# A change to a kernel

A Trainium2 kernel in raw Bass. Each change is traced through the code before it is run; then its result is given, and at the end why.

## The inputs

From the reference program:

~~~python
kernel_name = 'mk_decoder_preln_d1_seqx_r2_945b1c'
~~~

The reference program's inputs, by name, type and shape:

~~~text
x: float32 [4, 1024, 512]
ctx_1024: float32 [4, 64, 512]
mask_Bx1xSxS2_ik1: int32 [4, 1, 1024, 64]
L0_attn_W_qkv: float32 [512, 1536]
L0_attn_W_out: float32 [512, 512]
L0_attn_b_out: float32 [512]
L0_xattn_Wq: float32 [512, 512]
L0_xattn_bq: float32 [512]
L0_xattn_Wk: float32 [512, 512]
L0_xattn_bk: float32 [512]
L0_xattn_Wv: float32 [512, 512]
L0_xattn_bv: float32 [512]
L0_xattn_Wo: float32 [512, 512]
L0_ffn_w1: float32 [512, 2048]
L0_ffn_b1: float32 [2048]
L0_ffn_w2: float32 [2048, 512]
L0_ffn_b2: float32 [512]
~~~

## The kernel

This version passes the check below. Parts that the changes do not touch are left out, as marked.

~~~python
import concourse.bass as bass
from concourse import mybir
from contextlib import ExitStack
P = 128
BATCH, SEQ, E = 4, 1024, 512
EC = E // P
TILE = 512
NB = TILE // P
TILES = BATCH * SEQ // TILE
TILES_PER_BATCH = SEQ // TILE
KEYS = 64
HEADS, HEAD_DIM = 16, 32
# ... lines 13 to 29 left out
LN3_BANK = (7, 5, 6, 4)
def decoder_layer_program(nc, x, ctxT, mask, wqkvT, woutT, b_out, xwqT, bq, xwkT, bk, xwvT, bv, xwoT,
                          w1, b1, w2, b2, out):
    fp32, fp32r, i32 = mybir.dt.float32, mybir.dt.float32r, mybir.dt.int32
    ALU, ACT, AX = mybir.AluOpType, mybir.ActivationFunctionType, mybir.AxisListType
    def product(pe, out_ap, lhs, rhs, start, stop):
        pe.matmul(out_ap, lhs[1], rhs[0], start=start, stop=False)
        pe.matmul(out_ap, lhs[0], rhs[1], start=False, stop=False)
        return pe.matmul(out_ap, lhs[0], rhs[0], start=False, stop=stop)
    def f(ap):
        return ap.bitcast(fp32)
    def cols(n, width=P):
        return slice(n * width, (n + 1) * width)
    x_blocks = x.rearrange("b (n p) e -> (b n) p e", p=P)
    out_blocks = out.rearrange("b (n p) e -> (b n) p e", p=P)
    x2_dram = nc.dram_tensor("x2_dram", (TILES * NB, P, E), fp32).ap()
    keys_dram = nc.dram_tensor("keys_dram", (BATCH, P, EC * KEYS), fp32).ap()
    values_dram = nc.dram_tensor("values_dram", (BATCH, P, E), fp32).ap()
    whole = ExitStack()
    with whole:
        def names(stack):
            def sb(name, shape, dt=fp32):
                return stack.enter_context(nc.sbuf_tensor(name, shape, dt))
            def pair(name, shape):
                return sb(name + "_hi", shape, fp32r), sb(name + "_lo", shape, fp32r)
            def sem(name):
                return stack.enter_context(nc.semaphore(name))
            return sb, pair, sem
        def at(hl, *index):
            return tuple(part[(slice(None),) + index] for part in hl)
        sb, pair, sem = names(whole)
        bank = [whole.enter_context(nc.psum_tensor(f"bank{i}", [P, TILE], fp32)) for i in range(8)]
        ident = sb("ident", [P, P])
        resid = sb("resid", [P, 2, NB, E])
        zn = sb("zn", [P, NB, E])
        zT_parts = sb("zT", [P, 2, EC, TILE], fp32r)
# ... lines 66 to 72 stand in the diff
        minus_half = sb("minus_half", [P, NB])
        x_loaded = [sem(f"x_loaded{i}") for i in range(NB)]
        x2_stored = [sem(f"x2_stored{i}") for i in range(NB)]
        x2_loaded = [sem(f"x2_loaded{i}") for i in range(NB)]
        w1_loaded = [sem(f"w1_loaded{i}") for i in range(STAGES)]
        w2_loaded = [sem(f"w2_loaded{i}") for i in range(STAGES)]
        ln1, ln2, ln3 = (tuple(sem(f"{n}_{what}") for what in ("stats", "mv", "ve", "rstd", "ready"))
                         for n in ("ln1", "ln2", "ln3"))
        z1_ready, z2_ready, z3_ready = ln1[4], ln2[4], ln3[4]
        z1T_done, z1T_hi, z1T_lo = sem("z1T_done"), sem("z1T_hi"), sem("z1T_lo")
        z2T_done, z2T_hi, z2T_lo = sem("z2T_done"), sem("z2T_hi"), sem("z2T_lo")
        z3T_done, z3T_hi, z3T_lo = sem("z3T_done"), sem("z3T_hi"), sem("z3T_lo")
        filled = sem("filled")
        def chunks(ap):
            return ap.rearrange("p (c t) -> p c t", c=EC)
        def norm_stats(dve, rows_of, mv, ln, t):
            for i in range(NB):
                dve.bn_stats(stats[:, i, :], rows_of(i)).then_inc(ln[0], 1)
            dve.wait_ge(ln[0], NB * (t + 1))
            dve.nop(nofuse=True)
            for i in range(NB):
                dve.bn_aggr(mv[:, i, :], stats[:, i, :]).then_inc(ln[1], 1)
        def norm_rstd(pool, mv, ve, rstd, ln, t):
            pool.wait_ge(ln[1], NB * (t + 1))
            pool.nop(nofuse=True)
            pool.tensor_scalar(ve[:, :], mv[:, :, 1], LN_EPS, None, ALU.add).then_inc(ln[2], 1)
            pool.wait_ge(ln[2], t + 1)
            pool.tensor_tensor(rstd[:, :], ve[:, :], minus_half[:, :], ALU.pow).then_inc(ln[3], 1)
        def norm_rows(dve, rows_of, mv, rstd, ln, t):
            dve.wait_ge(ln[3], t + 1)
            for i in range(NB):
                dve.tensor_scalar(zn[:, i, :], rows_of(i), mv[:, i, 0:1], rstd[:, i:i + 1],
                                  ALU.subtract, ALU.mult).then_inc(ln[4], 1)
        def transposed_rows(pe, ready, t, i, to_bank, done):
            pe.wait_ge(ready, NB * t + i + 1)
            for c in range(EC):
                last = pe.transpose(bank[to_bank][:, cols(c)], zn[:, i, cols(c)], ident[:, :])
            last.then_inc(done, 1)
        def transpose_high(act, i, from_bank, done, made, t):
            act.wait_ge(done, NB * t + i + 1)
            act.activation(zT[0][:, :, cols(i)], chunks(bank[from_bank][:, :]), ACT.Copy).then_inc(made, 1)
        def transpose_low(dve, i, from_bank, hi_made, made, t):
            dve.wait_ge(hi_made, NB * t + i + 1)
            dve.tensor_tensor(zT[1][:, :, cols(i)], chunks(bank[from_bank][:, :]), f(zT[0][:, :, cols(i)]),
                              ALU.subtract).then_inc(made, 1)
        def transposed_chunks(pe, t, first_bank):
            pe.wait_ge(z1_ready, NB * (t + 1))
            for c in range(EC):
                for i in range(NB):
                    last = pe.transpose(bank[first_bank + c][:, cols(i)], zn[:, i, cols(c)], ident[:, :])
                last.then_inc(z1T_done, 1)
        def chunk_high(act, t, c, first_bank):
            act.wait_ge(z1T_done, EC * t + c + 1)
            act.activation(zT[0][:, c, :], bank[first_bank + c][:, :], ACT.Copy).then_inc(z1T_hi, 1)
        def chunk_low(dve, t, c, first_bank):
            dve.wait_ge(z1T_hi, EC * t + c + 1)
            dve.tensor_tensor(zT[1][:, c, :], bank[first_bank + c][:, :], f(zT[0][:, c, :]), ALU.subtract
                              ).then_inc(z1T_lo, 1)
        def load_ff_weights(sp, c):
            s = c % STAGES
            sp.dma_start(w1_raw[:, s, :, :], w1[:, cols(c)].rearrange("(c p) n -> p c n", p=P)
                         ).then_inc(w1_loaded[s], 16)
            sp.dma_start(w2_raw[:, s, :], w2[cols(c), :]).then_inc(w2_loaded[s], 16)
        def load_x2(sp, t, slot, i):
            sp.dma_start(resid[:, slot, i, :], x2_dram[t * NB + i, :, :]).then_inc(x2_loaded[i], 16)
        layer = ExitStack()
        with layer:
            sb, pair, sem = names(layer)
            wqk = pair("wqk", [P, EC, E])
            wvo = pair("wvo", [P, EC, E])
            wq = pair("wq", [P, EC, E])
            wo = pair("wo", [P, EC, E])
            x_in = sb("x_in", [P, NB, E])
            bq_col = sb("bq_col", [P, EC])
            bout_row = sb("bout_row", [P, E])
            causal = sb("causal", [P, P])
            kb_hi, kb_lo = sb("kb_hi", [P, PAIRS, P], fp32r), sb("kb_lo", [P, EC, P], fp32r)
            vb = pair("vb", [P, PAIRS, P])
# ... lines 151 to 156 stand in the diff
                RAWS, PARTS = 2 * NB, 8
                part = pair("part", [P, PARTS, E])
                ctx_raw = sb("ctx_raw", [P, EC, BATCH, KEYS])
                ctx2 = pair("ctx2", [P, EC, BATCH, 2, KEYS])
                keysT = sb("keysT", [P, BATCH, EC, KEYS])
                values = sb("values", [P, BATCH, E])
                bk_col = sb("bk_col", [P, EC])
                bv_row = sb("bv_row", [P, E])
                raw_loaded = [sem(f"raw_loaded{i}") for i in range(RAWS)]
                ctx_loaded, bias_loaded = sem("ctx_loaded"), sem("bias_loaded")
                split_hi, split_lo, split_lo_pool = sem("split_hi"), sem("split_lo"), sem("split_lo_pool")
                ctx_hi, ctx_lo = sem("ctx_hi"), sem("ctx_lo")
                shaped, part_used = sem("shaped"), sem("part_used")
                wqk_done, wvo_done, keys_done, values_done = (
                    sem("wqk_done"), sem("wvo_done"), sem("keys_done"), sem("values_done"))
                wqk_hi, wqk_lo, wvo_hi, wvo_lo = sem("wqk_hi"), sem("wqk_lo"), sem("wvo_hi"), sem("wvo_lo")
                keys_out, values_out = sem("keys_out"), sem("values_out")
                def raw(n):
                    return resid[:, n % RAWS // NB, n % NB, :]
                CHUNKS = [wqkvT[h * E + c * P:h * E + (c + 1) * P, :] for c in range(EC) for h in (0, 1)]
                for c in range(EC):
                    CHUNKS += [wqkvT[2 * E + c * P:2 * E + (c + 1) * P, :], woutT[cols(c), :]]
                CHUNKS += [w[cols(c), :] for w in (xwkT, xwvT, xwqT, xwoT) for c in range(EC)]
                FOLDED = 24
                TARGET = [at(part, n % PARTS) for n in range(FOLDED)]
                TARGET += [at(w, c) for w in (wq, wo) for c in range(EC)]
                with nc.Block() as block:
                    @block.sync
                    def _(sp):
                        for n, w in enumerate(CHUNKS):
                            if n >= RAWS:
                                sp.wait_ge(split_lo, n - RAWS + 1)
                            sp.dma_start(raw(n), w).then_inc(raw_loaded[n % RAWS], 16)
                            if n == RAWS - 1:
                                sp.dma_start(ctx_raw[:, :, :, :], ctxT.rearrange("(c p) b k -> p c b k", p=P)
                                             ).then_inc(ctx_loaded, 16)
# ... lines 193 to 220 left out
                                           ).then_inc(ctx_hi, 1)
                        for n in range(8, 16):
                            split_high(n)
                        evacuate_high(wqk, 0, wqk_done, wqk_hi)
                        for n in range(16, 24):
                            split_high(n)
                        evacuate_high(wvo, 4, wvo_done, wvo_hi)
                        for n in range(24, 32):
                            split_high(n)
                        act.wait_ge(bias_loaded, 64)
                        act.wait_ge(keys_done, 1)
                        for m in range(EC):
                            act.activation(keysT[:, :, m, :], bank[m][:, 0:BATCH * KEYS].rearrange(
                                "p (b k) -> p b k", b=BATCH), ACT.Identity, bias=bk_col[:, m:m + 1]
                                ).then_inc(keys_out, 1)
                        for c in range(EC):
                            chunk_high(act, 0, c, 0)
                    @block.vector
                    def _(dve):
                        def split_low(n):
                            dve.wait_ge(split_hi, n + 1)
                            dve.tensor_tensor(TARGET[n][1], raw(n), f(TARGET[n][0]), ALU.subtract
                                              ).then_inc(split_lo, 1)
                        def evacuate_low(hl, banks, hi, made):
                            for m in range(EC):
                                dve.wait_ge(hi, m + 1)
                                dve.tensor_tensor(hl[1][:, m, :], bank[banks + m][:, :], f(hl[0][:, m, :]),
                                                  ALU.subtract).then_inc(made, 1)
                        for n in range(8):
                            split_low(n)
                        for d in range(2):
                            dve.wait_ge(ctx_hi, d + 1)
                            dve.tensor_tensor(ctx2[1][:, :, :, d, :], ctx_raw[:, :, :, :],
                                              f(ctx2[0][:, :, :, d, :]), ALU.subtract).then_inc(ctx_lo, 1)
                        for n in range(8, 16):
                            split_low(n)
                        evacuate_low(wqk, 0, wqk_hi, wqk_lo)
# ... lines 258 to 266 stand in the diff
                        for b in range(BATCH):
                            dve.tensor_tensor(values[:, b, :], bank[4 + b][:, :], bv_row[:, :], ALU.add
                                              ).then_inc(values_out, 1)
                        for c in range(EC):
                            chunk_low(dve, 0, c, 0)
                    @block.gpsimd
                    def _(pool):
                        pool.memset(ident[:, :], 0.0).then_inc(filled, 1)
                        pool.memset(causal[:, :], 0.0).then_inc(filled, 1)
                        pool.memset(minus_half[:, :], -0.5).then_inc(filled, 1)
                        for part_ in (kb_hi, kb_lo, *vb):
                            pool.memset(f(part_[:, :, :]), 0.0).then_inc(filled, 1)
                        pool.wait_ge(filled, 7)
                        pool.affine_select(out=ident[:, :], in_=ident[:, :], compare_op=ALU.not_equal, fill=1.0,
                                           base=0, pattern=[[-1, P]], channel_multiplier=1).then_inc(shaped, 1)
                        pool.affine_select(out=causal[:, :], in_=causal[:, :], compare_op=ALU.is_ge, fill=MASKED,
                                           base=0, pattern=[[-1, P]], channel_multiplier=1).then_inc(shaped, 1)
                        norm_rstd(pool, mv1, ve1, rstd1, ln1, 0)
                        for n in range(FOLDED, len(CHUNKS)):
                            pool.wait_ge(split_hi, n + 1)
                            pool.tensor_tensor(TARGET[n][1], raw(n), f(TARGET[n][0]), ALU.subtract
                                               ).then_inc(split_lo_pool, 1)
                        pool.wait_ge(shaped, 2)
                        pool.wait_ge(split_lo_pool, len(CHUNKS) - FOLDED)
                    @block.tensor
                    def _(pe):
                        def fold(first_chunk, banks, done):
                            for c in range(EC):
                                n = first_chunk + 2 * c
                                pe.wait_ge(split_lo, n + 2)
                                for m in range(EC):
                                    last = product(pe, bank[banks + m][:, :], at(part, n % PARTS, cols(m)),
                                                   at(part, (n + 1) % PARTS), c == 0, c == EC - 1)
                                last.then_inc(part_used if c < EC - 1 else done, 1)
                                if c == EC - 1:
                                    pe.wait_ge(done, 1)
# ... lines 303 to 324 left out
            with both:
                sb, pair, sem = names(both)
# ... lines 327 to 330 left out
                act_in = sb("act_in", [P, 3, TILE])
                mask_i = sb("mask_i", [P, TILE], i32)
                mask_f = f(mask_i[:, :])
                keys_now = sb("keys_now", [P, EC, KEYS])
                values_now = sb("values_now", [P, E])
                prob = sb("prob", [P, NB, P])
                probT = pair("probT", [P, TILE])
                nmax, nbias = sb("nmax", [P, NB]), sb("nbias", [P, NB])
                sums, den, rden = sb("sums", [P, NB]), sb("den", [P, NB]), sb("rden", [P, NB])
# ... lines 340 to 344 left out
                y_lo, v_lo, pT_lo, q_lo, o_lo = sem("y_lo"), sem("v_lo"), sem("pT_lo"), sem("q_lo"), sem("o_lo")
# ... lines 346 to 367 left out
                def pipeline(engine, step, peeled=0):
                    step(0, None, 0)
                    step(1, 0, 1)
                    with engine.Fori(0, (TILES - 2 - peeled) // 2) as n:
                        for u in range(2):
                            step(2 * n + u + 2, 2 * n + u + 1, u)
                    for t in range(TILES - peeled, TILES):
                        step(t, t - 1, t % 2)
                    step(None, TILES - 1, 0)
                def first(t):
                    return isinstance(t, int) and t == 0
                with nc.Block() as block:
                    @block.sync
                    def _(sp):
# ... lines 382 to 393 left out
                        def step(a, b, par):
# ... lines 395 to 402 left out
                            elif isinstance(a, int) and a == TILES - 1:
                                for i in range(NB):
                                    sp.wait_ge(x1_ready, NB * a + i + 1)
                                    sp.dma_start(x_in[:, i, :], x2_dram[i, :, :]).then_inc(x_loaded[i], 16)
# ... lines 407 to 417 left out
                    def _(pool):
# ... lines 419 to 422 left out
                        def step(a, b, par):
                            if a is not None and not first(a):
                                norm_rstd(pool, mv1, ve1, rstd1, ln1, a)
                            if a is None:
                                norm_rstd(pool, mv3, ve3, rstd3, ln3, 0)
# ... lines 428 to 430 left out
                            if a is not None:
                                pool.wait_ge(z1_ready, NB * (a + 1))
                                for i in range(NB):
                                    pool.tensor_tensor(x_in[:, i, :], x_in[:, i, :], bout_row[:, :], ALU.add
# ... lines 435 to 442 left out
                    def _(act):
# ... lines 444 to 446 left out
                        def v_high(a, i):
                            act.wait_ge(v_done, NB * a + i + 1)
                            act.activation(yv[0][:, i, :], bank[VALUE_BANK[i]][:, :], ACT.Copy).then_inc(v_hi, 1)
# ... lines 450 to 457 left out
                        def step(a, b, par):
                            if b is not None:
                                act.wait_ge(kv_loaded, 32 * (b + 1))
                                for hi, source in SECOND + [(hi, source) for (hi, _), source in BLOCKS]:
                                    act.activation(hi, source, ACT.Copy).then_inc(kv_hi, 1)
                                for m in range(EC):
                                    act.wait_ge(q_done, EC * b + m + 1)
                                    for n, r in enumerate(HALVES):
                                        act.activation(qo[n][r, m, :], bank[m][r, :], ACT.Identity,
                                                       bias=bq_col[r, m:m + 1]).then_inc(q_hi, 1)
                            if a is not None and not first(a):
                                for c in range(EC):
                                    chunk_high(act, a, c, 4)
                            if b is not None:
                                for j in range(4):
                                    silu(b, j)
                            if a is not None:
                                for m in range(EC):
                                    y_high(a, m)
                                act.wait_ge(s1_bias, a + 1)
                                for i in range(NB):
                                    act.activation(prob[:, i, :], prob[:, i, :], ACT.Exp, bias=nbias[:, i:i + 1],
                                                   scale=SELF_SCALE, accum_out=sums[:, i:i + 1]
                                                   ).then_inc(s1_exp, 1)
                                v_high(a, 0)
                                v_high(a, 1)
                            if b is not None:
                                if a is None:
                                    for i in range(NB):
                                        transpose_high(act, i, FIRST_BANK[i], z3T_done, z3T_hi, 0)
                                o_high(b, 0)
                                o_high(b, 1)
                                silu(b, 4)
                                silu(b, 5)
                            if a is not None:
                                act.wait_ge(pT_done, a + 1)
# ... lines 494 to 502 stand in the diff
                                o_high(b, 3)
                            if a is not None:
                                for i in range(NB):
                                    transpose_high(act, i, BLOCK_BANK[i], z2T_done, z2T_hi, a)
                        act.wait_ge(kv_stored, 32)
                        pipeline(act, step)
                    @block.vector
                    def _(dve):
                        def low(hl, m, from_bank, hi_made, made, value):
                            dve.wait_ge(hi_made, value)
                            dve.tensor_tensor(hl[1][:, m, :], bank[from_bank][:, :], f(hl[0][:, m, :]),
                                              ALU.subtract).then_inc(made, 1)
                        def v_low(a, i):
                            low(yv, i, VALUE_BANK[i], v_hi, v_lo, NB * a + i + 1)
                        def o_low(b, m):
                            low(qo, m, OUT_BANK[m], o_hi, o_lo, EC * b + m + 1)
                        def q_low(b, m):
                            for n, r in enumerate(HALVES):
                                dve.wait_ge(q_hi, 2 * (EC * b + m) + n + 1)
                                dve.scalar_tensor_tensor(qo[n][HALVES[1 - n], m, :], bank[m][r, :],
                                                         bq_col[r, m:m + 1], f(qo[n][r, m, :]), ALU.add,
                                                         ALU.subtract).then_inc(q_lo, 1)
                        def mask_scores(b, j):
                            dve.wait_ge(s2_done, PAIRS * b + j + 1)
                            if j >= 3:
                                dve.wait_ge(attn_lo, PAIRS * b + j - 2)
                            dve.scalar_tensor_tensor(act_in[:, j % 3, :], bank[SCORE_BANK[j]][:, :], CROSS_SCALE,
                                                     mask_f[:, :], ALU.mult, ALU.mult).then_inc(s2_masked, 1)
# ... lines 531 to 545 stand in the diff
                                                  ).then_inc(mask_ready, 1)
                                dve.wait_ge(kv_hi, len(SECOND + BLOCKS) * (b + 1))
                                for (hi, lo), source in BLOCKS:
                                    dve.tensor_tensor(lo, source, f(hi), ALU.subtract).then_inc(kv_ready, 1)
                            if a is not None and not first(a):
                                dve.wait_ge(z2T_done, NB * a)
                                norm_rows(dve, lambda i: x_in[:, i, :], mv1, rstd1, ln1, a)
                            if a is None:
                                dve.wait_ge(z2T_done, NB * TILES)
                                norm_rows(dve, lambda i: x_in[:, i, :], mv3, rstd3, ln3, 0)
                            if b is not None:
                                for m in range(EC):
                                    q_low(b, m)
                            if a is not None and not first(a):
                                for c in range(EC):
                                    chunk_low(dve, a, c, 4)
                            if b is not None:
                                dve.wait_ge(mask_ready, b + 1)
                                for j in range(4):
                                    mask_scores(b, j)
                            if a is not None:
                                for m in range(EC):
                                    low(yv, m, 4 + m, y_hi, y_lo, EC * a + m + 1)
                                for i in range(NB):
                                    if i % 2 == 0:
                                        dve.wait_ge(s1_done, 2 * a + i // 2 + 1)
                                    dve.tensor_tensor(prob[:, i, :], self_scores(i, 0), causal[:, :], ALU.add
                                                      ).then_inc(s1_large, 1)
                                for i in range(NB):
                                    dve.wait_ge(s1_large, NB * a + i + 1)
                                    dve.tensor_tensor(prob[:, i, :], self_scores(i, 1), prob[:, i, :], ALU.add
                                                      ).then_inc(s1_masked, 1)
                                dve.wait_ge(s1_masked, NB * (a + 1))
                                dve.reduce_max(nmax[:, :], prob[:, :, :], AX.X, negate=True).then_inc(s1_max, 1)
# ... lines 580 to 587 stand in the diff
                                dve.reciprocal(rden[:, :], den[:, :]).then_inc(s1_rden, 1)
                                dve.wait_ge(s1_rden, a + 1)
                                for i in range(NB):
                                    dve.tensor_scalar(prob[:, i, :], prob[:, i, :], rden[:, i:i + 1], None, ALU.mult
                                                      ).then_inc(prob_ready, 1)
# ... lines 593 to 601 stand in the diff
                                dve.wait_ge(pT_hi, a + 1)
                                dve.tensor_tensor(probT[1][:, :], bank[1][:, :], f(probT[0][:, :]), ALU.subtract
                                                  ).then_inc(pT_lo, 1)
                            if b is not None:
                                mask_scores(b, 7)
                            if a is not None:
                                v_low(a, 2)
                                v_low(a, 3)
                                dve.wait_ge(x_biased, NB * (a + 1))
                                for i in range(NB):
                                    dve.wait_ge(pv_done, NB * a + i + 1)
                                    if b is not None and not first(b):
                                        dve.wait_ge(x2_stored[i], 16 * b)
                                    dve.tensor_tensor(x1_rows(i, par), bank[BLOCK_BANK[i]][:, :], x_in[:, i, :],
                                                      ALU.add).then_inc(x1_ready, 1)
# ... lines 617 to 629 stand in the diff
                                o_low(b, 3)
                            def second_residual(i):
                                dve.wait_ge(proj_done, NB * b + i + 1)
# ... lines 633 to 640 stand in the diff
                            if b is not None:
                                second_residual(3)
                        dve.wait_ge(kv_stored, 32)
                        pipeline(dve, step)
                    @block.tensor
                    def _(pe):
                        def project(to_bank, lhs, rhs, done):
                            for c in range(EC):
                                last = product(pe, bank[to_bank][:, :], lhs(c), rhs(c), c == 0, c == EC - 1)
                            last.then_inc(done, 1)
                        def value_rows(i):
                            project(VALUE_BANK[i], lambda c: at(zT, c, cols(i)), lambda c: at(wvo, c), v_done)
                        def cross_scores(m):
                            for n, r in enumerate(HALVES):
                                pe.matmul(bank[SCORE_BANK[2 * m + n]][:, :], kb_lo[r, m, :], qo[n][r, m, :],
                                          start=True, stop=False)
                            for n in range(2):
                                pe.matmul(bank[SCORE_BANK[2 * m + n]][:, :], kb_hi[:, 2 * m + n, :],
                                          qo[n][:, m, :], start=False, stop=True).then_inc(s2_done, 1)
                        def cross_output(b, m):
                            pe.wait_ge(attn_lo, PAIRS * b + 2 * m + 2)
                            for n in range(2):
                                j = 2 * m + n
                                last = product(pe, bank[OUT_BANK[m]][:, :], at(vb, j), at(attn, j % 4),
                                               n == 0, n == 1)
                            last.then_inc(o_done, 1)
                        def output_rows(b, i):
                            for c in range(EC):
                                if i == 0 and c > 0:
                                    pe.wait_ge(o_lo, EC * b + c + 1)
                                last = product(pe, bank[PROJ_BANK[i]][:, :], at(qo, c, cols(i)), at(wo, c),
                                               c == 0, c == EC - 1)
                            last.then_inc(proj_done, 1)
                        def step(a, b, par):
                            if b is not None:
                                pe.wait_ge(z2T_lo, NB * (b + 1))
                                for m in range(EC):
                                    if m == 1 and not first(b):
                                        pe.wait_ge(x2_ready, NB * b)
                                    project(m, lambda c: at(wq, c, cols(m)), lambda c: at(zT, c), q_done)
                            if a is not None and not first(a):
# ... lines 682 to 687 left out
                            if a is not None:
                                for m, c in [(m, 0) for m in range(EC)] + [(m, c) for m in range(EC)
                                                                           for c in range(1, EC)]:
                                    if c == 0:
                                        pe.wait_ge(z1T_lo, EC * a + m + 1)
                                    last = product(pe, bank[4 + m][:, :], at(wqk, c, cols(m)), at(zT, c),
                                                   c == 0, c == EC - 1)
                                    if c == EC - 1:
                                        last.then_inc(y_done, 1)
                                if b is not None:
                                    pe.wait_ge(s2_masked, PAIRS * b + 4)
                                value_rows(0)
                                pe.wait_ge(y_lo, EC * (a + 1))
                                for i in range(NB):
                                    for c in range(EC):
                                        pe.matmul(self_scores(i, slice(None)), yv[0][:, c, cols(i)],
                                                  zT_parts[:, :, c, cols(i)], start=c == 0, stop=False)
                                        last = pe.matmul(self_scores(i, 1), yv[1][:, c, cols(i)],
                                                         zT[0][:, c, cols(i)], start=False, stop=c == EC - 1)
                                    if i % 2 == 1:
                                        last.then_inc(s1_done, 1)
                                value_rows(1)
                            else:
                                for i in range(NB):
                                    transposed_rows(pe, z3_ready, 0, i, FIRST_BANK[i], z3T_done)
                                pe.wait_ge(s2_masked, PAIRS * b + 4)
                            if b is not None:
                                if a is None:
                                    pe.wait_ge(z3T_lo, NB)
                                cross_output(b, 0)
                                cross_output(b, 1)
                                cross_scores(2)
                                if a is not None:
                                    pe.wait_ge(s1_masked, NB * (a + 1))
                                cross_scores(3)
                            if b is None:
                                value_rows(2)
# ... lines 725 to 744 stand in the diff
                                cross_output(b, 2)
                                cross_output(b, 3)
                                for i in range(3):
                                    output_rows(b, i)
                            if a is not None:
                                for i in range(NB):
                                    transposed_rows(pe, z2_ready, a, i, BLOCK_BANK[i], z2T_done)
                            if b is not None:
                                output_rows(b, 3)
                        pipeline(pe, step)
        feed = ExitStack()
        with feed:
            sb, pair, sem = names(feed)
            w1p = pair("w1p", [P, EC, FF])
            w2p = pair("w2p", [P, FC, E])
            b1_col = sb("b1_col", [P, FC])
            b2_row = sb("b2_row", [P, E])
            hid = pair("hid", [P, 4, TILE])
            gelu_out = sb("gelu_out", [P, 2, TILE])
            out_stored = [sem(f"out_stored{i}") for i in range(NB)]
            b_loaded, x2_biased = sem("b_loaded"), sem("x2_biased")
            w1_hi, w1_lo, w2_hi, w2_lo = sem("w1_hi"), sem("w1_lo"), sem("w2_hi"), sem("w2_lo")
            up_done, hid_full, hid_lo, out_ready = sem("up_done"), sem("hid_full"), sem("hid_lo"), sem("out_ready")
            down_done, rows_done = sem("down_done"), sem("rows_done")
            DOWNS = FC - 1
            def feed_tiles(engine, step):
                step(0, True, 0)
                with engine.Fori(0, (TILES - 2) // 2) as n:
                    for u in range(2):
                        step(2 * n + u + 1, True, 1 - u)
                step(TILES - 1, False, 1)
            def splits_weights(t):
                return isinstance(t, int) and t == 0
            with nc.Block() as block:
                @block.sync
                def _(sp):
                    def step(t, more, par):
                        if splits_weights(t):
                            sp.dma_start(b1_col[:, :], b1).then_inc(b_loaded, 16)
                            sp.dma_start(b2_row[:, :], b2.partition_broadcast(P)).then_inc(b_loaded, 16)
                            for i in range(NB):
                                sp.wait_ge(x2_stored[i], 16 * TILES)
# ... lines 787 to 804 left out
                    for i in range(NB):
                        sp.wait_ge(out_stored[i], 16 * TILES)
                @block.gpsimd
                def _(pool):
# ... lines 809 to 823 left out
                    def step(t, more, par):
# ... lines 825 to 829 left out
                        if more:
                            norm_rstd(pool, mv3, ve3, rstd3, ln3, t + 1)
# ... lines 832 to 861 left out
                def _(dve):
# ... lines 863 to 866 left out
                    def step(t, more, par):
                        for c in range(FC):
                            if splits_weights(t) and c + 2 < FC:
                                split_w1(c + 2)
                            if c == 8 and more:
                                for i in range(NB):
                                    dve.wait_ge(x2_loaded[i], 16 * (t + 2))
                                dve.nop(nofuse=True)
                                norm_stats(dve, lambda i: resid[:, 1 - par, i, :], mv3, ln3, t + 1)
                            if c == 12 and more:
                                dve.wait_ge(z3T_done, NB * (t + 1))
                                norm_rows(dve, lambda i: resid[:, 1 - par, i, :], mv3, rstd3, ln3, t + 1)
# ... lines 879 to 936 left out
def kernel(x, ctx_1024, mask_Bx1xSxS2_ik1, L0_attn_W_qkv, L0_attn_W_out, L0_attn_b_out, L0_xattn_Wq, L0_xattn_bq,
# ... lines 938 to 944 left out
    mask_tiles = np.asarray(mask_Bx1xSxS2_ik1).reshape(TILES, TILE, KEYS).transpose(0, 2, 1)
# ... lines 946 to 963 left out
~~~

## The check

Each version is built for the chip and then run in the instruction-level simulator with its race detector on. The run must end, and the outputs must be finite and agree with the reference within bounds. A version can fail by a data race, a semaphore race, a deadlock, NaN or inf, wrong values, a read of memory that it has not written, or a refusal by the build. The simulator fills memory that was never written with NaN and refuses most reads of bytes that still belong to an earlier tile.

## Change 1, to the kernel above

~~~diff
--- before.py
+++ after.py
@@ -66,7 +66,7 @@
         zT = zT_parts[:, 0, :, :], zT_parts[:, 1, :, :]
         w1_raw = sb("w1_raw", [P, STAGES, EC, P])
         w2_raw = sb("w2_raw", [P, STAGES, E])
-        stats = sb("stats", [P, NB, 6])
+        stats, stats1 = sb("stats", [P, NB, 6]), sb("stats1", [P, NB, 6])
         mv1, mv2, mv3 = sb("mv1", [P, NB, 2]), sb("mv2", [P, NB, 2]), sb("mv3", [P, NB, 2])
         ve1, ve2, ve3 = sb("ve1", [P, NB]), sb("ve2", [P, NB]), sb("ve3", [P, NB])
         rstd1, rstd2, rstd3 = sb("rstd1", [P, NB]), sb("rstd2", [P, NB]), sb("rstd3", [P, NB])
@@ -151,6 +151,12 @@
             kv_stored = sem("kv_stored")
             def load_x(sp, t, i):
                 sp.dma_start(x_in[:, i, :], x_blocks[t * NB + i, :, :]).then_inc(x_loaded[i], 16)
+            def next_stats(dve, t, blocks):
+                for i in blocks:
+                    dve.wait_ge(x_loaded[i], 16 * (t + 1))
+                dve.nop(nofuse=True)
+                for i in blocks:
+                    dve.bn_stats(stats1[:, i, :], x_in[:, i, :]).then_inc(ln1[0], 1)
             setup = ExitStack()
             with setup:
                 sb, pair, sem = names(setup)
@@ -258,9 +264,10 @@
                         for n in range(16, 24):
                             split_low(n)
                         evacuate_low(wvo, 4, wvo_hi, wvo_lo)
+                        next_stats(dve, 0, range(NB))
+                        dve.wait_ge(ln1[0], NB)
                         for i in range(NB):
-                            dve.wait_ge(x_loaded[i], 16)
-                        norm_stats(dve, lambda i: x_in[:, i, :], mv1, ln1, 0)
+                            dve.bn_aggr(mv1[:, i, :], stats1[:, i, :]).then_inc(ln1[1], 1)
                         norm_rows(dve, lambda i: x_in[:, i, :], mv1, rstd1, ln1, 0)
                         dve.wait_ge(bias_loaded, 64)
                         dve.wait_ge(values_done, 1)
@@ -494,9 +501,11 @@
                                 act.activation(probT[0][:, :], bank[1][:, :], ACT.Copy).then_inc(pT_hi, 1)
                             if b is not None:
                                 silu(b, 6)
+                            if a is not None:
+                                v_high(a, 2)
+                            if b is not None:
                                 silu(b, 7)
                             if a is not None:
-                                v_high(a, 2)
                                 v_high(a, 3)
                             if b is not None:
                                 o_high(b, 2)
@@ -531,15 +540,12 @@
                         def x1_rows(i, par):
                             return resid[:, par, i, :]
                         def step(a, b, par):
-                            if a is not None and not first(a):
-                                for i in range(NB):
-                                    dve.wait_ge(x_loaded[i], 16 * (a + 1))
+                            if b is not None:
+                                dve.wait_ge(ln1[0], NB * (b + 2))
                                 dve.nop(nofuse=True)
-                                norm_stats(dve, lambda i: x_in[:, i, :], mv1, ln1, a)
-                            if a is None:
-                                for i in range(NB):
-                                    dve.wait_ge(x_loaded[i], 16 * (TILES + 1))
-                                norm_stats(dve, lambda i: x_in[:, i, :], mv3, ln3, 0)
+                                mv, ln = (mv3, ln3) if a is None else (mv1, ln1)
+                                for i in range(NB):
+                                    dve.bn_aggr(mv[:, i, :], stats1[:, i, :]).then_inc(ln[1], 1)
                             if b is not None:
                                 dve.wait_ge(mask_loaded, 32 * (b + 1))
                                 dve.tensor_scalar(mask_f[:, :], mask_i[:, :], 0.0, None, ALU.not_equal
@@ -580,8 +586,6 @@
                                 dve.wait_ge(s1_max, a + 1)
                                 dve.tensor_scalar(nbias[:, :], nmax[:, :], SELF_SCALE, None, ALU.mult
                                                   ).then_inc(s1_bias, 1)
-                                v_low(a, 0)
-                                v_low(a, 1)
                                 dve.wait_ge(s1_exp, NB * (a + 1))
                                 dve.tensor_scalar(den[:, :], sums[:, :], DEN_EPS, None, ALU.add).then_inc(s1_den, 1)
                                 dve.wait_ge(s1_den, a + 1)
@@ -593,9 +597,12 @@
                             else:
                                 for i in range(NB):
                                     transpose_low(dve, i, FIRST_BANK[i], z3T_hi, z3T_lo, 0)
-                            if b is not None:
-                                o_low(b, 0)
-                                o_low(b, 1)
+                            for i in range(2):
+                                if a is not None:
+                                    v_low(a, i)
+                                if b is not None:
+                                    o_low(b, i)
+                            if b is not None:
                                 for j in range(4, 7):
                                     mask_scores(b, j)
                             if a is not None:
@@ -617,13 +624,14 @@
                                 dve.wait_ge(x1_ready, NB * (a + 1))
                                 dve.nop(nofuse=True)
                                 for i in range(NB):
-                                    if b is not None and i >= 2:
-                                        o_low(b, i)
+                                    if b is not None and i in (1, 2):
+                                        o_low(b, i + 1)
                                     dve.bn_stats(stats[:, i, :], x1_rows(i, par)).then_inc(ln2[0], 1)
                                 dve.wait_ge(ln2[0], NB * (a + 1))
                                 dve.nop(nofuse=True)
                                 for i in range(NB):
                                     dve.bn_aggr(mv2[:, i, :], stats[:, i, :]).then_inc(ln2[1], 1)
+                                next_stats(dve, a + 1, (0, 1))
                                 norm_rows(dve, lambda i: x1_rows(i, par), mv2, rstd2, ln2, a)
                             else:
                                 o_low(b, 2)
@@ -633,8 +641,12 @@
                                 dve.tensor_tensor(resid[:, 1 - par, i, :], bank[PROJ_BANK[i]][:, :],
                                                   resid[:, 1 - par, i, :], ALU.add).then_inc(x2_ready, 1)
                             if b is not None:
-                                for i in range(3):
-                                    second_residual(i)
+                                second_residual(0)
+                                second_residual(1)
+                            if a is not None:
+                                next_stats(dve, a + 1, (2, 3))
+                            if b is not None:
+                                second_residual(2)
                             if a is not None:
                                 for i in range(NB):
                                     transpose_low(dve, i, BLOCK_BANK[i], z2T_hi, z2T_lo, a)
@@ -725,20 +737,19 @@
                                 value_rows(3)
                             if a is not None:
                                 pe.wait_ge(prob_ready, NB * (a + 1))
-                                pe.wait_ge(v_lo, NB * a + 2)
+                                pe.wait_ge(v_lo, NB * a + 1)
                                 for i in range(NB):
                                     last = pe.transpose(bank[1][:, cols(i)], prob[:, i, :], ident[:, :])
                                 last.then_inc(pT_done, 1)
                                 if b is not None:
-                                    pe.wait_ge(o_lo, EC * b + 2)
-                                    value_rows(2)
-                                    value_rows(3)
+                                    for i in (2, 3):
+                                        pe.wait_ge(o_lo, EC * b + i - 1)
+                                        value_rows(i)
                                 pe.wait_ge(pT_lo, a + 1)
                                 if b is not None:
                                     pe.wait_ge(s2_masked, PAIRS * (b + 1))
                                 for i in range(NB):
-                                    if i >= 2:
-                                        pe.wait_ge(v_lo, NB * a + i + 1)
+                                    pe.wait_ge(v_lo, NB * a + max(i, 1) + 1)
                                     product(pe, bank[BLOCK_BANK[i]][:, :], at(probT, cols(i)), at(yv, i), True, True
                                             ).then_inc(pv_done, 1)
                             if b is not None:
~~~

### Trace

1. The hunks, in diff order.
 - Top: adds `stats1` ([P, NB, 6], 96 bytes per partition) beside `stats`.
 - Layer scope: adds `next_stats`, which waits on `x_loaded`, reads `x_in`, writes `stats1` and increments `ln1[0]`.
 - Setup vector block: tile 0 statistics go through `next_stats`, then an explicit `bn_aggr` into `mv1` with `ln1[1]`.
 - Scalar step: `v_high(a, 2)` moves ahead of `silu(b, 7)`.
 - Vector step start: both `norm_stats` calls (`ln1, a` and `ln3, 0`) go; a wait on `ln1[0]` and `bn_aggr` into `mv1` or `mv3` replace them.
 - Vector middle: `v_low(a, 0)` and `v_low(a, 1)` move after the probabilities, interleaved with `o_low`.
 - Vector LN2 part: `o_low(b, 2)` and `o_low(b, 3)` move to i = 1, 2; `next_stats(a + 1, (0, 1))` is added.
 - Vector tail: `next_stats(a + 1, (2, 3))` between `second_residual(1)` and `second_residual(2)`.
 - Tensor: thresholds on `v_lo` and `o_lo` change around `pT`, `value_rows(2)`, `value_rows(3)` and the probability products.

2. Count of `ln1[0]`. Setup adds NB = 4 and waits for 4. `step(0, None, 0)` has b None, so no aggregation; its two `next_stats` calls add 4, giving 8. `step(1, 0, 1)` waits `NB * (b + 2)` = 8. A middle step a = 4, b = 3 waits 20; setup and steps 0 to 3 supplied 4 + 16 = 20. TILES = 4·1024/512 = 8. The last call has a None, b = 7 and waits 36; setup and eight steps supplied 4 + 32 = 36. This count closes.

3. Count of `x_loaded[i]`. `next_stats(dve, a + 1, ...)` waits 16·(a + 2). At a = 0 that is 32, the second load. At a = 7 it is 144, the ninth load, which is the printed `sp.dma_start(x_in[:, i, :], x2_dram[i, :, :])` under `a == TILES - 1`. That load waits `x1_ready` at NB·7 + i + 1, and the vector queue has issued all four x1 additions before `next_stats`. No cycle arises there. The ordinary load lines of the sync step are left out.

4. Can `stats1` be overwritten while still being aggregated? The aggregation in step a increments `ln1[1]`; the pool's `norm_rstd` waits for it and leads to `ln1[3]`, and `norm_rows` waits `ln[3]`. The next `bn_stats` into `stats1` follows that wait on the same queue. The read after write is guarded by `dve.wait_ge(ln1[0], ...)`. The Trainium skill warns that same-engine read-after-write on the Vector engine needs a semaphore, and this is one. For the `x_in` read, the pool rewrites `x_in` only after `z1_ready` NB·(a + 1), which lies behind that same chain. Closed.

5. Can `stats` be reused too early? It now serves LN2 and the feed stage. LN2's `bn_aggr` reads it, then `norm_rows` waits `ln2[3]`, which depends on `ln2[1]`. The next LN2 write comes after. Closed.

6. Moved `v_low` and `o_low`. Does the tensor engine wait on something that now comes too late? PE waits `prob_ready`, then `v_lo` ≥ NB·a + 1. On the vector queue `prob_ready` comes first, then `v_low(a, 0)`, whose `v_hi` comes from `v_high(a, 0)`, issued after the exponentials. `o_low(b, 0)` needs `o_high(b, 0)`, fed by `cross_output(b, 0)`, which PE issues before its `prob_ready` wait. `v_low(a, 1)` needs `value_rows(1)`, also issued earlier. `value_rows(2)` waits `o_lo` ≥ EC·b + 1 and `value_rows(3)` ≥ EC·b + 2; both are supplied. No cycle.

7. Scalar reorder. `v_high(a, 2)` waits for `value_rows(2)`, which needs `pT_done`'s transposes and `o_low(b, 0)`, neither dependent on `silu(b, 7)`. `mask_scores(b, 7)` follows `pT_lo`, whose `pT_hi` ACT issues earlier. The products wait `max(i, 1) + 1`: 2, 2, 3, 4, so each `yv` row is complete before use. The bank tables are left out, so exact bank reuse is not traceable from the print; the printed waits show no dropped index.

8. `o_low(b, 2)` and `o_low(b, 3)` still run once each in order; `output_rows(b, 0)` waits EC·b + c + 1. The `second_residual` order 0, 1, 2, 3 is kept; `next_stats(a + 1, (2, 3))` between them waits only on x loads gated by `x1_ready`. Closed on the printed lines.

9. The removed block. What went with `norm_stats(dve, lambda i: x_in[:, i, :], mv3, ln3, 0)`? It did four `bn_stats` with `.then_inc(ln[0], 1)`, so `ln3[0]` rose to 4, and four `bn_aggr` that raised `ln3[1]` to 4. The replacement uses `mv, ln = (mv3, ln3) if a is None` and increments only `ln[1]`. The statistics increments of that tile now go to `ln1[0]` through `next_stats`. Hence `ln3[1]` still reaches 4 and the pool's `norm_rstd(pool, mv3, ve3, rstd3, ln3, 0)` passes, but `ln3[0]` remains 0 at the end of the layer stage.

10. Does anything wait on `ln3[0]`? The feed vector block, at c == 8 with `more` true, calls `norm_stats(dve, lambda i: resid[:, 1 - par, i, :], mv3, ln3, t + 1)`. The first call is `step(0, True, 0)`, so t = 0 and the argument is 1. Inside, four `bn_stats` raise `ln3[0]` from 0 to 4. Then `dve.wait_ge(ln[0], NB * (t + 1))` waits for 4·2 = 8. Earlier the count was 4 + 4 = 8. Now it is 4.

11. Could another increment bring 8? `ln3` is a tuple allocated once in the whole-kernel scope. `norm_rstd` increments indices 2 and 3, `norm_rows` index 4, `next_stats` only `ln1[0]`. In the passing code the four from the layer stage and the four from the feed stage meet the wait exactly. An extra increment elsewhere would have made that wait pass before the statistics landed. The diff touches no feed line. The vector queue is in order, so later `norm_stats` calls cannot be reached to supply the missing four.

12. Consequence. The vector engine stops at that wait in feed tile 0. The four `bn_aggr` are never issued, `ln3[1]` stays 4, pool's `norm_rstd(..., t + 1)` waits for 8, and the third normalization of tile 1 never appears. Every engine runs out of progress.

13. Ranking. The missing `ln3[0]` increments are certain on every schedule. No race was established earlier in the layer stage; bank reuse under the new `v_lo` and `o_lo` thresholds is the remaining unknown and only possible. The forecast is a hang in the feed stage.

Verdict before the run: it deadlocks (chance of passing: 3 in 100).

### Result

The version deadlocked.

~~~text
DeadlockException: Deadlock detected!
simulate(): machine quiescent with 35 timeline(s) still parked — deadlock:
  core 0 I-3985: parked on SemWait { wait: SyncWait { sync_type: semaphore, id: 216, ant_name: Some("w1_lo"), wait_mode: sem_ge_imm, wait_value: Some(12), wait_reg: None }, receive_overhead_ns: 0 }
  core 0 I-4208: parked on SemWait { wait: SyncWait { sync_type: semaphore, id: 117, ant_name: Some("w2_loaded2"), wait_mode: sem_ge_imm, wait_value: Some(80), wait_reg: None }, receive_overhead_ns: 35 }
  core 0 I-4339: parked on SemWait { wait: SyncWait { sync_type: semaphore, id: 221, ant_name: Some("hid_lo"), wait_mode: sem_ge_imm, wait_value: Some(9), wait_reg: None }, receive_overhead_ns: 8 }
  core 0 I-4822: parked on SemWait { wait: SyncWait { sync_type: semaphore, id: 128, ant_name: Some("ln3_stats"), wait_mode: sem_ge_imm, wait_value: Some(8), wait_reg: None }, receive_overhead_ns: 11 }
  core 0 I-5446: parked on SemWait { wait: SyncWait { sync_type: semaphore, id: 221, ant_name: Some("hid_lo"), wait_mode: sem_ge_imm, wait_value: Some(9), wait_reg: None }, receive_overhead_ns: 29 }
[cut]
~~~

## Trying a fix

Steps 9 to 11 found it: "ln3_stats" with wait_value 8 is `norm_stats` at feed t = 0, holding 4. The first four now count in `ln1[0]`, so the wait must be `NB * t`: call t is the t-th, and its argument starts at 1.

~~~diff
--- before.py
+++ after.py
@@ -89,5 +89,5 @@
             for i in range(NB):
                 dve.bn_stats(stats[:, i, :], rows_of(i)).then_inc(ln[0], 1)
-            dve.wait_ge(ln[0], NB * (t + 1))
+            dve.wait_ge(ln[0], NB * t)
             dve.nop(nofuse=True)
             for i in range(NB):
~~~

Feed calls with arguments 1 to 7 bring `ln3[0]` to 4 through 28, and each wait asks for exactly that total, so every `bn_aggr` still waits for all its statistics. Every printed call of `norm_stats` is now in the feed stage; a left-out call is unlikely. The hang lay after the layer stage, so its counts close, but a wrong value there may still show. No space is added. Chance of passing: 90 in 100.

The patched version passed the check.

The pass confirms the missing four as the fault, and no second fault showed behind it; the patched version was not run on a chip. The patch cures: each wait asks for the full count that the feed calls supply, and no part of the change is given up. It ties `norm_stats` to callers whose first argument is 1. That no other call remains was, as the forecast said, likely for the left-out lines.

## Why change 1 failed

A `wait_ge` for more than its semaphore can still reach never passes; the rule comes from the code. Before the change, the layer's last `norm_stats` call, on `mv3` and `ln3`, supplied the four increments that the feed's first wait counted on. A chip would likely hang too (not run); the Trainium skill's page Debugging Trainium Hangs lists unsatisfiable semaphore waits as a hang cause.

The trace in hindsight. The forecast was right, and by the real cause: steps 9 and 10 decided it. Step 8 rested on left-out lines where it says the loads are gated by `x1_ready`; only the last tile's load is printed. Step 11's claim that nothing else raises `ln3[0]` leans on left-out feed lines, and the message bears it out. The doubt of steps 7 and 13 about bank reuse under the new `v_lo` and `o_lo` thresholds is settled for the simulator only: the patched version keeps those lines and passed.

To carry over. When a change moves a block's increments onto another semaphore, recount the old semaphore at every later wait on it, including helper calls in a later stage that the diff leaves alone.
